# A change to a kernel

A Trainium2 kernel in raw Bass. Each change is traced through the code before it is run; then its result is given, and at the end why.

## The inputs

From the reference program:

~~~python
kernel_name = 'mk_flamingo_gated_d1_seqx_r4_5f5b74'
~~~

The reference program's inputs, by name, type and shape:

~~~text
x: float32 [4, 512, 512]
ctx_2048: float32 [4, 1024, 512]
g_xattn: float32 [1]
g_ffn: float32 [1]
L0_xattn_Wq: float32 [512, 512]
L0_xattn_bq: float32 [512]
L0_xattn_Wkv: float32 [512, 1024]
L0_xattn_bkv: float32 [1024]
L0_xattn_Wp: float32 [512, 512]
L0_xattn_bp: float32 [512]
L0_ffn_w1: float32 [2048, 512]
L0_ffn_b1: float32 [2048]
L0_ffn_ln_g: float32 [2048]
L0_ffn_ln_b: float32 [2048]
L0_ffn_w2: float32 [512, 2048]
L0_ffn_b2: float32 [512]
~~~

## The kernel

This version passes the check below. Parts that the changes do not touch are left out, as marked.

~~~python
from contextlib import ExitStack
import numpy as np
import concourse.bass as bass
from concourse import mybir
F32 = mybir.dt.float32
BF16 = mybir.dt.bfloat16
FP16 = mybir.dt.float16
U16 = mybir.dt.uint16
U8 = mybir.dt.uint8
ALU = mybir.AluOpType
ACT = mybir.ActivationFunctionType
AX_X = mybir.AxisListType.X
# ... lines 13 to 15 left out
CT = C // P
# ... lines 17 to 29 left out
UNITS = H * QT
# ... lines 31 to 78 left out
def project_queries(nc, t, kept, next_loads):
    with ExitStack() as stack:
# ... lines 81 to 132 left out
        QPER = 6
# ... lines 134 to 140 left out
        with nc.Block() as block:
# ... lines 142 to 233 left out
            def _(dve):
# ... lines 235 to 237 left out
                def step(g, s):
# ... lines 239 to 242 left out
                    done = QPER * (g - 4)
                    if live(g - 4, QT):
                        after(dve, q_ready, g - 3)
                        after(dve, q_math, done)
# ... lines 247 to 252 left out
                    if live(g - 4, QT):
                        dve.wait_ge(q_math, done + 1)
# ... lines 255 to 261 left out
                    if live(g - 4, QT):
                        dve.wait_ge(q_math, done + 2)
# ... lines 264 to 266 left out
                    if live(g - 4, QT):
                        dve.wait_ge(q_math, done + 3)
# ... lines 269 to 274 left out
                    if live(g - 4, QT):
                        dve.wait_ge(q_math, done + 4)
                        dve.tensor_copy(sq_tiles[:, :, ds(g - 4, 1)].rearrange("p h a -> p (h a)"), small[:, 1, :])
                        dve.reciprocal(small[:, 2, :], small[:, 1, :]).then_inc(q_math, 1)
                        dve.wait_ge(q_math, done + 5)
                        dve.scalar_tensor_tensor(heads(scaled[r][:, :]), heads(raw[r][:, :]), QK_SCALE, per_head(small[:, 2, :]),
                                                 ALU.mult, ALU.mult).then_inc(q_math, 1)
                        dve.wait_ge(q_math, done + 6)
# ... lines 283 to 318 left out
def project_keys_values(nc, t, kept, wk, bk, wv, bp, gates, weights_in, gates_in, ctx_in, ctx_loaded, w_in, w_loaded, k_first, q_first):
    with ExitStack() as stack:
# ... lines 321 to 368 left out
        NPER = 5
# ... lines 370 to 378 left out
        with nc.Block() as block:
# ... lines 380 to 541 left out
            def _(dve):
# ... lines 543 to 551 left out
                def step(g):
                    if live(g - 1, KT):
                        r = (g - 1) % 2
                        done = NPER * (g - 1)
                        dve.wait_ge(k_ready, g)
                        after(dve, kq_ready, g - 2)
                        after(dve, kv_math, done)
                        dve.tensor_tensor(raw[r][:, :], ps_k[r][:, :], bk[:, :], ALU.add).then_inc(kv_math, 1)
                        dve.wait_ge(kv_math, done + 1)
                        dve.tensor_reduce(small[r][:, 0, :], heads(raw[r][:, :]), AX_X, ALU.max,
                                          apply_absolute_value=True).then_inc(kv_math, 1)
                        dve.wait_ge(kv_math, done + 2)
                        dve.tensor_scalar(small[r][:, 1, :], small[r][:, 0, :], 1.0 / 127.0, 1e-8, ALU.mult, ALU.max).then_inc(kv_math, 1)
                        dve.wait_ge(kv_math, done + 3)
                        dve.reciprocal(small[r][:, 2, :], small[r][:, 1, :]).then_inc(kv_math, 1)
                        dve.wait_ge(kv_math, done + 4)
# ... lines 568 to 593 left out
def attend_and_finish(nc, t, kept, o_sum, den, wp, bp, head_area, stored):
    with ExitStack() as stack:
# ... lines 596 to 666 left out
        PAIRS = QT // 2
# ... lines 668 to 749 left out
        early, late = head_areas
# ... lines 751 to 757 left out
        ln_g = late[:, 0:INNER]
        squares = late[:, INNER:HEAD_AREA].bitcast(BF16)
# ... lines 760 to 775 left out
        def pair_of(r):
            return (2 * r, 2 * r + 1) if 0 <= r < PAIRS else ()
        def both(tensor, r):
            return tensor[:, 2 * r:2 * r + 2]
        LAST, APART = PAIRS - 1, 2 * PAIRS - 5
        def out_bank(i):
            return ps_v if i >= APART and i % 2 else ps_o
        with nc.Block() as block:
            @block.sync
            def _(sp):
# ... lines 786 to 853 left out
                for r in range(1, PAIRS + 3):
# ... lines 855 to 861 left out
                    for i in pair_of(r - 2):
# ... lines 863 to 866 left out
                    for i in pair_of(r - 3):
# ... lines 868 to 871 left out
            def _(pe):
# ... lines 873 to 883 left out
                def weigh(r):
                    h = r // QT
                    if r % QT == 0:
                        pe.wait_ge(v_turned[h % 2], 16 * (h // 2 + 1))
                    pe.wait_ge(probs_ready, r * PIECES + PIECES)
                    after(pe, o_kept, r)
                    for k in range(KT):
                        last = pe.matmul(ps_o[:, 0:D], probsT[r % C_BUFS][:, k, :],
                                         v_head[h % 2][:, k * D:(k + 1) * D], start=(k == 0), stop=(k == KT - 1))
                    last.then_inc(pv_ready, 1)
                def turn_out(i):
                    pe.wait_ge(out_scaled, i + 1)
                    after(pe, out_kept, i)
                    after(pe, x_ready, min(i, 2))
                    for k in range(CT):
                        last = pe.transpose(ps_in[:, k, :], out_now[i % 2][:, k * P:(k + 1) * P], kept["ident32"][:, :])
                    last.then_inc(out_turned, 1)
                def project(i, first=0, stop=CT):
                    if first == 0:
                        if i == 0:
                            pe.wait_ge(wp_ready, CT)
                        pe.wait_ge(out_kept, i + 1)
                        after(pe, x_ready, i)
                    for k in range(first, stop):
                        last = pe.matmul(mixed_bank(i), outT[:, k, :], wp[:, k, :], start=(k == 0), stop=(k == CT - 1))
                    if stop == CT:
                        last.then_inc(proj_ready, 1)
                def early_work(i, k):
                    if k is None:
                        turn_out(i)
                    else:
                        project(i, k, k + 1)
                def step(g, s):
# ... lines 917 to 919 left out
                    for j in range(NCH):
# ... lines 921 to 924 left out
                                last = pe.matmul(buffer[:, x:x + 512], q_head[slot][:, at:at + P],
                                                 k_head[slot][:, STARTS[j] + x:STARTS[j] + x + 512], start=True, stop=True)
                            last.then_inc(scores_ready, 1)
                        if j == 0 and live(g, UNITS) and chunk_of(g):
                            value_chunk(*chunk_of(g))
                        elif j == 0 and live(g, UNITS):
                            if (g, j) in EARLY_PE:
                                early_work(*EARLY_PE[g, j])
                            elif live(g - V_LAG, UNITS):
                                keep_clock(g - 1, slot, at, 3)
                        if j == 1 and live(g - V_LAG, UNITS):
                            weigh(g - V_LAG)
                        if j == 2 and live(g - V_LAG, UNITS):
                            if (g, j) in EARLY_PE:
                                early_work(*EARLY_PE[g, j])
                            else:
                                keep_clock(g, slot, at, 3)
                for g in range(UNITS):
                    step(g, g % UNROLL)
                def turn_ints(i):
                    pe.wait_ge(upped_1_ready, i + 1)
                    pe.wait_ge(parts_ready, i // 2 + 1)
                    after(pe, ints_kept, i)
                    for k in range(CT):
                        pe.transpose(ps_n[:, k, :], upped_1[i % 2][:, k * P:(k + 1) * P], kept["ident16"][:, :])
                    pe.transpose(ps_n[0:NINE, CT, :].bitcast(BF16), inv_parts[i // 2 % 2][:, i % 2, :],
                                 kept["identb"][:, :]).then_inc(ints_turned, 1)
                def first_product(i):
                    pe.wait_ge(ints_kept, i + 1)
                    if i == 0:
                        pe.wait_ge(b1_loaded, 16)
                        pe.wait_ge(scaled_ready, UNITS * NCH)
                    for half in range(HALVES):
                        after(pe, silu_ready, HALVES * (i - 1) + half + 1)
                        for j in range(half * FF_HALF, (half + 1) * FF_HALF, C):
                            bank = ps_h[half][:, j - half * FF_HALF:j - half * FF_HALF + C]
                            for k in range(CT):
                                pe.matmul(bank, ints_1[i % 2][:, k, :], kept["w1T"][:, k, j:j + C], start=(k == 0), stop=False)
                            last = pe.matmul(bank, inv_T[i % 2][:, :], b1_rows[:, j:j + C], start=False, stop=True)
                        last.then_inc(h_ready, 1)
                def sum_weights():
                    pe.wait_ge(o_kept, UNITS)
                    for k in range(IT):
                        last = pe.matmul(ps_o[0:P // 2, :], ones[:, 0:P // 2], kept["w2T"][:, k, :], start=(k == 0), stop=(k == IT - 1))
                    last.then_inc(sums_ready, 1)
                def second_product(i):
                    pe.wait_ge(sum_math, 3)
                    pe.wait_ge(ints_2_turned[i % TURN_BUFS], 16 * (i // TURN_BUFS + 1))
                    bank = out_bank(i)
                    if i == APART:
                        pe.wait_ge(out_kept, QT)
                    else:
                        after(pe, result_ready, i if i < APART else i - 1)
                    pe.matmul(bank[:, :], less[:, :], sum_parts, start=True, stop=False)
                    for k in range(IT):
                        last = pe.matmul(bank[:, :], turned[i % TURN_BUFS][:, k, :], kept["w2T"][:, k, :], start=False, stop=(k == IT - 1))
                    last.then_inc(out_ready, 1)
                pe.wait_ge(fin_const, 2)
                weigh(UNITS - 5)
                for i in pair_of(0):
# ... lines 985 to 1007 stand in the diff
                    act.wait_ge(chunk_done, chunk_index(group, j, CT - 1) + 1)
                    if j == 0:
                        act.wait_ge(ints_ready, 4 * group)
                    act.activation(values[:, j * BLOCK:(j + 1) * BLOCK], ps_v[:, :], ACT.Identity,
                                   bias=kept["bv"][:, group:group + 1], scale=1.0).then_inc(block_kept, 1)
                def quantise_values(group, i):
                    cols = slice(i * QUARTER, (i + 1) * QUARTER)
                    if i == 0:
                        after(act, scale_math, 3 * group)
                        if group:
                            for slot in range(2):
                                act.wait_ge(v_turned[slot], 16 * 2 * group)
                    act.activation(values[:, cols], values[:, cols], ACT.Identity,
                                   bias=round_up[:, 0:1], scale=kept["v_inv"][:, group:group + 1]).then_inc(v_upped, 1)
                    act.wait_ge(v_upped, 4 * group + i + 1)
                    act.activation(value_ints[:, cols], values[:, cols], ACT.Copy, bias=-ROUND).then_inc(ints_ready, 1)
                def keep_heads(r):
                    act.wait_ge(pv_ready, r + 1)
                    act.copy(o_sum[:, (r % QT) * C + (r // QT) * D:(r % QT) * C + (r // QT + 1) * D],
                             ps_o[:, 0:D]).then_inc(o_kept, 1)
                def exponentials(g):
                    u = g % S_BUFS
                    act.wait_ge(row_ready, g + 1)
                    if live(g - R_BUFS, UNITS):
                        act.wait_ge(pairs_turned[g % T_BUFS], (g // T_BUFS) * 16)
                    act.activation(pairs[g % R_BUFS][:, :].bitcast(U8).rearrange("p (c two) -> p two c", two=2),
                                   scaled[u][:, :].rearrange("p (two c) -> p two c", two=2), ACT.Exp,
                                   bias=bias_row[:, u:u + 1], scale=-1.0, accum_out=den[:, g:g + 1]).then_inc(pairs_ready, 1)
                def scale_weights(k):
                    if k == 0:
                        act.wait_ge(wp_loaded, 16)
                        act.wait_ge(scale_math, 3 * (GROUPS - 1))
                    act.activation(wp[:, k, :], wp[:, k, :], ACT.Copy, scale=kept["sv"][:, k:k + 1]).then_inc(wp_ready, 1)
                def keep_out(i):
                    act.wait_ge(out_turned, i + 1)
                    after(act, proj_ready, i)
                    act.copy(outT, ps_in).then_inc(out_kept, 1)
                def silu(i):
                    if i == 0:
                        act.wait_ge(pairs_ready, UNITS)
                    after(act, upped_2_ready, i - ROW_BUFS + 1)
                    for half in range(HALVES):
                        act.wait_ge(h_ready, HALVES * i + half + 1)
                        act.activation(rows[i % ROW_BUFS][:, half * FF_HALF:(half + 1) * FF_HALF], ps_h[half], ACT.Silu,
                                       scale=step_1[:, i:i + 1]).then_inc(silu_ready, 1)
                def gelu(i):
                    act.wait_ge(silu_ready, HALVES * (i + 1))
                    act.activation(rows[i % ROW_BUFS], rows[i % ROW_BUFS], ACT.Gelu,
                                   accum_out=h_sum[:, i:i + 1]).then_inc(gelu_ready, 1)
                def deviate(i):
                    act.wait_ge(mean_ready, i + 1)
                    after(act, dev_ready if i % 2 else y_sq_ready, i)
                    act.activation(squares, rows[i % ROW_BUFS], ACT.Square, bias=mean_neg[:, i:i + 1],
                                   accum_out=dev[:, i:i + 1]).then_inc(dev_ready, 1)
                def square(i):
                    act.wait_ge(y_ready, i + 1)
                    if i % 2:
                        act.wait_ge(y_sq_ready, i)
                    elif i == 2 * LAST:
                        act.wait_ge(dev_ready, QT)
                    act.activation(squares, rows[i % ROW_BUFS], ACT.Square, accum_out=y_sq[:, i:i + 1]).then_inc(y_sq_ready, 1)
                def centre(i):
                    act.wait_ge(mean_less_ready, i + 1)
                    after(act, upped_1_ready, i - 1)
                    act.activation(centred[i % 2], slot(i), ACT.Identity, bias=mean_less[:, i:i + 1], scale=1.0).then_inc(centred_ready, 1)
                def keep_ints(i):
                    act.wait_ge(ints_turned, i + 1)
                    after(act, h_ready, HALVES * (i - 1))
                    act.activation(ints_1[i % 2][:, :, :], ps_n[:, 0:CT, :], ACT.Copy, bias=-UP16S)
                    act.copy(inv_T[i % 2][:, :], ps_n[0:NINE, CT, :].bitcast(BF16)).then_inc(ints_kept, 1)
                act.wait_ge(const, 1)
                for g in range(UNITS):
                    if g < V_FIRST:
                        quantise_values(0, 2 * g)
                        quantise_values(0, 2 * g + 1)
                    if chunk_of(g) and chunk_of(g)[2] == CT - 1:
                        keep_values(*chunk_of(g)[0:2])
                    i = (g % GROUP_UNITS - INTS_AT) // 2
                    if g % 2 == 0 and 0 <= i < 4 and g // GROUP_UNITS + 1 < GROUPS:
                        quantise_values(g // GROUP_UNITS + 1, i)
                    if live(g - O_LAG, UNITS):
                        keep_heads(g - O_LAG)
                    if g in WP_SCALE:
                        scale_weights(WP_SCALE.index(g))
                    if g == 246:
                        keep_out(0)
                    if g == 250:
                        keep_out(1)
                    if g == 251:
                        centre(0)
                    if g == 254:
                        centre(1)
                    if g == UNITS - 1:
                        keep_ints(0)
                    exponentials(g)
                keep_ints(1)
                for r in range(1, PAIRS + 3):
                    mixed, fed, normed = pair_of(r), pair_of(r - 1), pair_of(r - 2)
                    if r == 1:
                        keep_heads(UNITS - 4)
                    if mixed:
                        keep_out(mixed[0])
                    if fed:
                        silu(fed[0])
                    if r == 1:
# ... lines 1113 to 1126 stand in the diff
                    else:
                        for i in fed:
                            gelu(i)
                        if r == 1:
                            keep_heads(UNITS - 1)
                        if fed:
                            deviate(fed[0])
                        if mixed:
                            centre(mixed[1])
                        if fed:
                            deviate(fed[1])
                    for i in mixed:
                        keep_ints(i)
            @block.gpsimd
            def _(pool):
                def lowest(g):
                    u = g % S_BUFS
                    pool.wait_ge(scaled_ready, (g + 1) * NCH)
                    after(pool, row_ready, g)
                    pool.tensor_scalar(low_row[:, :], low[u][:, 0:1], low[u][:, 1:2], low[u][:, 2:3],
                                       ALU.min, ALU.min).then_inc(low_ready, 1)
                    pool.wait_ge(low_ready, g + 1)
                    pool.tensor_scalar(bias_row[:, u:u + 1], low_row[:, :], 1.0, LOG255, ALU.mult, ALU.add).then_inc(row_ready, 1)
                def unpack_half(g, parity):
                    b = g % T_BUFS
                    pool.wait_ge(pairs_turned[b], (g // T_BUFS + 1) * 16)
                    after(pool, pv_ready, g - C_BUFS + 1)
                    bytes_now = pairsT[b][:, :, :].rearrange("p k q -> p (k q)").bitcast(U8)
                    pool.tensor_copy(probsT[g % C_BUFS][:, parity * HALF:(parity + 1) * HALF, :].rearrange("p k q -> p (k q)"),
                                     bytes_now.rearrange("p (n two) -> p two n", two=2)[:, parity, :]).then_inc(probs_ready, 1)
                def unpack(g):
                    for parity in range(PIECES):
                        unpack_half(g, parity)
                def scale_out(i):
                    pool.wait_ge(p_step_ready, 2 if i < EARLY_TILES else 4)
                    pool.wait_ge(o_kept, min(UNITS - QT + i + 1, UNITS))
                    if i == 0:
                        pool.wait_ge(scores_ready, (UNITS - QT) * NCH)
                    after(pool, out_turned, i - 1)
                    pool.tensor_tensor(heads(out_now[i % 2]), heads(slot(i)), steps[:, :, i:i + 1].to_broadcast([P, H, D]),
                                       ALU.mult).then_inc(out_scaled, 1)
                def negate_mean(i):
                    pool.wait_ge(mv_ready, i + 1)
                    pool.tensor_scalar(mean_less[:, i:i + 1], mv[:, i, 0:1], -1.0, 0.0, ALU.mult, ALU.add).then_inc(mean_less_ready, 1)
                def invert_sd(r):
                    pool.tensor_scalar(both(var, r), mv[:, 2 * r:2 * r + 2, 1], 1.0 + EPS, EPS * EPS, ALU.mult, ALU.add).then_inc(var_ready, 1)
                    pool.wait_ge(var_ready, r + 1)
                    pool.tensor_tensor(both(rstd_1, r), both(var, r), power[:, :], ALU.pow).then_inc(rstd_1_ready, 1)
                def split_inverse(r):
                    parts = inv_parts[r % 2]
                    def third(a):
                        return parts[:, :, 3 * a:3 * a + 3]
                    whole = both(step_1_inv, r).unsqueeze(2)
                    rest = [inv_rest[:, a, :].unsqueeze(2) for a in range(2)]
                    done = 4 * r
                    pool.wait_ge(row_1_math, PER_1 * (r + 1))
                    after(pool, ints_turned, 2 * (r - 1))
                    pool.tensor_copy(third(0), whole.to_broadcast([P, 2, 3])).then_inc(inv_math, 1)
                    pool.wait_ge(inv_math, done + 1)
                    pool.tensor_tensor(rest[0], whole, parts[:, :, 0:1], ALU.subtract).then_inc(inv_math, 1)
                    pool.wait_ge(inv_math, done + 2)
                    pool.tensor_copy(third(1), rest[0].to_broadcast([P, 2, 3])).then_inc(inv_math, 1)
                    pool.wait_ge(inv_math, done + 3)
                    pool.tensor_tensor(rest[1], rest[0], parts[:, :, 3:4], ALU.subtract).then_inc(inv_math, 1)
                    pool.wait_ge(inv_math, done + 4)
# ... lines 1192 to 1195 left out
                def mean(i):
                    pool.wait_ge(gelu_ready, i + 1)
                    pool.tensor_tensor(mean_neg[:, i:i + 1], h_sum[:, i:i + 1], inv_n[:, :], ALU.mult).then_inc(mean_ready, 1)
                def invert_dev(r):
                    pool.wait_ge(dev_ready, 2 * r + 2)
                    pool.tensor_scalar(both(dev_mean, r), both(dev, r), 1.0 / INNER, EPS, ALU.mult, ALU.add).then_inc(dev_mean_ready, 1)
                    pool.wait_ge(dev_mean_ready, r + 1)
                    pool.tensor_tensor(both(rstd_2, r), both(dev_mean, r), power[:, :], ALU.pow).then_inc(rstd_2_ready, 1)
                def invert_dev_alone(i):
                    pool.wait_ge(dev_ready, i + 1)
                    pool.tensor_scalar(dev_mean[:, i:i + 1], dev[:, i:i + 1], 1.0 / INNER, EPS, ALU.mult, ALU.add).then_inc(dev_mean_ready, 1)
                    pool.wait_ge(dev_mean_ready, i - LAST + 1)
                    pool.tensor_tensor(rstd_2[:, i:i + 1], dev_mean[:, i:i + 1], power[:, 0:1], ALU.pow).then_inc(rstd_2_ready, 1)
                def invert_rms(r):
                    pool.wait_ge(y_sq_ready, 2 * r + 2)
                    pool.tensor_scalar(both(y_mean, r), both(y_sq, r), 1.0 / INNER, EPS, ALU.mult, ALU.add).then_inc(y_mean_ready, 1)
                    pool.wait_ge(y_mean_ready, r + 1)
                    pool.tensor_tensor(both(rms, r), both(y_mean, r), power[:, :], ALU.pow).then_inc(rms_ready, 1)
                def invert_rms_alone(i):
                    pool.wait_ge(y_sq_ready, i + 1)
                    pool.tensor_scalar(y_mean[:, i:i + 1], y_sq[:, i:i + 1], 1.0 / INNER, EPS, ALU.mult, ALU.add).then_inc(y_mean_ready, 1)
                    pool.wait_ge(y_mean_ready, i - LAST + 1)
                    pool.tensor_tensor(rms[:, i:i + 1], y_mean[:, i:i + 1], power[:, 0:1], ALU.pow).then_inc(rms_ready, 1)
                steps = den[:, :].rearrange("p (h i) -> p h i", i=QT)
                pool.memset(power[:, :], -0.5)
                pool.memset(ones[:, :], 1.0)
                pool.memset(less[:, :], -UP16S).then_inc(fin_const, 1)
                pool.memset(inv_n[:, :], -1.0 / INNER).then_inc(fin_const, 1)
                for g in range(UNITS - 1):
                    lowest(g)
                    if live(g - C_LAG, UNITS):
                        unpack(g - C_LAG)
                    if g == 244:
                        scale_out(0)
                    if g == 246:
                        scale_out(1)
                    if g == 249:
                        negate_mean(0)
                    if g == 253:
                        negate_mean(1)
                        invert_sd(0)
                lowest(UNITS - 1)
                unpack_half(UNITS - 3, 0)
                split_inverse(0)
                scale_out(2)
                unpack_half(UNITS - 3, 1)
                unpack(UNITS - 2)
                scale_out(3)
                unpack(UNITS - 1)
                for r in range(1, PAIRS + 2):
                    mixed, fed, normed = pair_of(r), pair_of(r - 1), pair_of(r - 2)
                    if mixed:
                        negate_mean(mixed[0])
                        if r + 1 < PAIRS:
                            scale_out(2 * r + 2)
                    if r >= 3 and fed:
                        pool.wait_ge(y_ready, 2 * r - 2)
                        for i in fed:
                            add_bias_2(i)
                    if r - 2 == LAST:
                        for i in normed:
                            invert_rms_alone(i)
                    elif normed:
                        invert_rms(r - 2)
                    for i in fed:
                        mean(i)
                        if r - 1 == LAST:
                            invert_dev_alone(i)
                    if mixed:
                        negate_mean(mixed[1])
                        invert_sd(r)
                        if r + 1 < PAIRS:
                            scale_out(2 * r + 3)
                        split_inverse(r)
                    if fed and r - 1 != LAST:
                        invert_dev(r - 1)
                    if r == 1:
                        pool.wait_ge(pv_ready, UNITS)
                        pool.memset(sum_parts, 0.0).then_inc(fin_const, 1)
                    if r == 2:
                        pool.wait_ge(b2_loaded, 16)
                        pool.tensor_scalar(b2, b2, gate_tanh[:, 1:2], 0.0, ALU.mult, ALU.add).then_inc(gated_ready, 1)
                        pool.wait_ge(gated_ready, 1)
                        for i in range(4):
                            add_bias_2(i)
            @block.vector
            def _(dve):
                dve.memset(round_up[:, :], ROUND).then_inc(const, 1)
                def add_mixed(i):
                    dve.wait_ge(x_loaded[i % X_BUFS], 16 * (i // X_BUFS + 1))
                    dve.wait_ge(proj_ready, i + 1)
                    dve.scalar_tensor_tensor(slot(i), mixed_bank(i), gate_tanh[:, 0:1], x_in[i % X_BUFS],
                                             ALU.mult, ALU.add).then_inc(x_ready, 1)
                    dve.wait_ge(x_ready, i + 1)
                    dve.bn_stats(stats[:, i % 2, :], slot(i)).then_inc(stats_ready, 1)
                    dve.wait_ge(stats_ready, i + 1)
                    dve.bn_aggr(mv[:, i, :], stats[:, i % 2, :]).then_inc(mv_ready, 1)
                def largest(i):
                    dve.wait_ge(centred_ready, i + 1)
                    dve.tensor_reduce(row_1[:, 0, i:i + 1], centred[i % 2], AX_X, ALU.max,
                                      apply_absolute_value=True).then_inc(max_ready, 1)
                def step_first(r):
                    done = PER_1 * r
                    part = [row_1[:, n, 2 * r:2 * r + 2] for n in range(5)]
                    dve.wait_ge(rstd_1_ready, r + 1)
                    dve.wait_ge(max_ready, 2 * r + 2)
                    dve.tensor_tensor(part[1], part[0], both(rstd_1, r), ALU.mult).then_inc(row_1_math, 1)
                    dve.wait_ge(row_1_math, done + 1)
                    dve.tensor_scalar(part[2], part[1], 1e-5, None, ALU.max).then_inc(row_1_math, 1)
                    dve.wait_ge(row_1_math, done + 2)
                    dve.tensor_scalar(both(step_1, r), part[2], w_part[:, 0:1], None, ALU.mult).then_inc(row_1_math, 1)
                    dve.reciprocal(part[3], part[2]).then_inc(row_1_math, 1)
                    dve.wait_ge(row_1_math, done + 4)
                    dve.reciprocal(both(step_1_inv, r), both(step_1, r)).then_inc(row_1_math, 1)
                    dve.scalar_tensor_tensor(part[4], part[3], 127.0, both(rstd_1, r), ALU.mult, ALU.mult).then_inc(row_1_math, 1)
                    dve.wait_ge(row_1_math, done + 6)
                def quantise_first(i):
                    after(dve, ints_turned, i - 1)
                    dve.tensor_scalar(upped_1[i % 2], centred[i % 2], row_1[:, 4, i:i + 1], UP16S,
                                      ALU.mult, ALU.add).then_inc(upped_1_ready, 1)
                def centre_row(i):
                    row = rows[i % ROW_BUFS]
                    dve.wait_ge(dev_ready, i + 1)
                    dve.scalar_tensor_tensor(row, row, mean_neg[:, i:i + 1], ln_g, ALU.add, ALU.mult).then_inc(u_ready, 1)
                def scale_row(i):
                    row = rows[i % ROW_BUFS]
                    dve.wait_ge(rstd_2_ready, i // 2 + 1 if i < 2 * LAST else i - LAST + 1)
                    dve.wait_ge(u_ready, i + 1)
                    dve.scalar_tensor_tensor(row, row, rstd_2[:, i:i + 1], ln_b, ALU.mult, ALU.add).then_inc(y_ready, 1)
                def normalise(i):
                    centre_row(i)
                    scale_row(i)
                def largest_2(i):
                    dve.wait_ge(y_ready, i + 1)
                    dve.tensor_reduce(y_max[:, i:i + 1], rows[i % ROW_BUFS], AX_X, ALU.max,
                                      apply_absolute_value=True).then_inc(y_max_ready, 1)
                def step_rows(first, stop, order, rms_done):
                    done = PER_2 * order
# ... lines 1334 to 1337 left out
                    dve.wait_ge(row_2_math, done + 1)
                    dve.tensor_scalar(part[1], part[0], 1e-5, None, ALU.max).then_inc(row_2_math, 1)
                    dve.wait_ge(row_2_math, done + 2)
                    dve.reciprocal(part[2], part[1]).then_inc(row_2_math, 1)
                    dve.tensor_scalar(step_2[:, first:stop], part[1], w2_step[:, 0:1], None, ALU.mult).then_inc(row_2_math, 1)
                    dve.wait_ge(row_2_math, done + 4)
                    dve.scalar_tensor_tensor(part[3], part[2], 127.0, rms[:, first:stop], ALU.mult, ALU.mult).then_inc(row_2_math, 1)
                    dve.wait_ge(row_2_math, done + 5)
                def step_second(r):
                    step_rows(2 * r, 2 * r + 2, r, r + 1)
                def step_second_alone(i):
                    step_rows(i, i + 1, i - LAST, i - LAST + 1)
                def quantise_second(i):
                    if i >= 2:
                        dve.wait_ge(ints_2_turned[(i - 2) % TURN_BUFS], 16 * ((i - 2) // TURN_BUFS + 1))
                    dve.tensor_scalar(upped_2[i % 2], rows[i % ROW_BUFS], row_2[:, 3, i:i + 1], UP16S,
                                      ALU.mult, ALU.add).then_inc(upped_2_ready, 1)
                def result(i):
                    dve.wait_ge(xb2_ready, i + 1)
                    dve.wait_ge(out_ready, i + 1)
                    dve.scalar_tensor_tensor(slot(i), out_bank(i)[:, :], step_2[:, i:i + 1], slot(i), ALU.mult, ALU.add).then_inc(result_ready, 1)
                def scale_group(group):
                    dve.wait_ge(block_kept, block_index(group + 1, 0))
                    dve.tensor_reduce(v_largest[:, :], values[:, :], AX_X, ALU.max,
                                      apply_absolute_value=True).then_inc(scale_math, 1)
                    dve.wait_ge(scale_math, 3 * (group - 1) + 1)
                    dve.tensor_scalar(kept["sv"][:, group:group + 1], v_largest[:, :], 1.0 / 127.0, 1e-8, ALU.mult, ALU.max).then_inc(scale_math, 1)
                    dve.wait_ge(scale_math, 3 * (group - 1) + 2)
                    dve.reciprocal(kept["v_inv"][:, group:group + 1], kept["sv"][:, group:group + 1]).then_inc(scale_math, 1)
                def invert_steps(first, stop):
                    steps = den[:, :].rearrange("p (h i) -> p h i", i=QT)[:, :, first:stop]
                    done = 0 if first == 0 else 2
                    dve.wait_ge(pairs_ready, UNITS - QT + stop)
                    dve.reciprocal(steps, steps).then_inc(p_step_ready, 1)
                    dve.wait_ge(p_step_ready, done + 1)
                    dve.tensor_scalar(steps, steps, 1e-8, None, ALU.max).then_inc(p_step_ready, 1)
                for g in range(UNITS):
                    if g == 246:
                        invert_steps(0, EARLY_TILES)
                    if g == 250:
                        add_mixed(0)
                    if g == 253:
                        largest(0)
                    if g == 254:
                        add_mixed(1)
                    if g % GROUP_UNITS == SCALE_AT and g // GROUP_UNITS + 1 < GROUPS:
                        scale_group(g // GROUP_UNITS + 1)
                    u = g % S_BUFS
                    after(dve, pairs_ready, g - S_BUFS + 1)
                    for j in range(NCH):
                        dve.wait_ge(scores_ready, g * NCH + (j + 1))
                        dve.tensor_scalar(scaled[u][:, STARTS[j]:STARTS[j] + WIDTHS[j]], scores[(g * NCH + j) % 2][:, 0:WIDTHS[j]],
                                          kept["nsq"][:, g:g + 1], None, ALU.mult, ALU.min,
                                          accum_out=low[u][:, j:j + 1]).then_inc(scaled_ready, 1)
                largest(1)
                step_first(0)
                for i in pair_of(0):
                    quantise_first(i)
                invert_steps(EARLY_TILES, QT)
                for r in range(1, LAST + 2):
                    mixed, normed, done = pair_of(r), pair_of(r - 2), pair_of(r - 3)
                    for i in normed:
                        if i == 0:
                            dve.wait_ge(norm_loaded, 32)
                        normalise(i)
                    if mixed:
                        add_mixed(mixed[0])
                    for i in normed:
                        largest_2(i)
                    if normed:
                        step_second(r - 2)
                    for i in normed:
# ... lines 1410 to 1419 stand in the diff
                            quantise_first(i)
                    if done:
                        result(done[1])
                    if r == 2:
                        dve.wait_ge(fin_const, 3)
                        dve.wait_ge(sums_ready, 1)
                        dve.tensor_copy(sum_hi, ps_o[0:P // 2, :]).then_inc(sum_math, 1)
                        dve.wait_ge(sum_math, 1)
                        dve.tensor_copy(sum_parts[0:1, :], sum_hi[0:1, :]).then_inc(sum_math, 1)
                        dve.tensor_tensor(sum_parts[D:D + 1, :], ps_o[D:D + 1, :], sum_hi[D:D + 1, :], ALU.subtract).then_inc(sum_math, 1)
                older, (one, other) = pair_of(LAST - 1), pair_of(LAST)
                normalise(one)
                largest_2(one)
                centre_row(other)
                step_second_alone(one)
                quantise_second(one)
                result(older[0])
                scale_row(other)
                largest_2(other)
                result(older[1])
                step_second_alone(other)
                quantise_second(other)
                result(one)
                result(other)
def gated_layer(nc, x, ctx_2048, g_xattn, g_ffn, L0_xattn_Wq, L0_xattn_bq, L0_xattn_Wkv, L0_xattn_bkv, L0_xattn_Wp, L0_xattn_bp,
                L0_ffn_w1, L0_ffn_b1, L0_ffn_ln_g, L0_ffn_ln_b, L0_ffn_w2, L0_ffn_b2, out):
    t = {
        "x": x, "ctx_2048": ctx_2048, "g_xattn": g_xattn, "g_ffn": g_ffn,
        "L0_xattn_Wq": L0_xattn_Wq, "L0_xattn_bq": L0_xattn_bq, "L0_xattn_Wkv": L0_xattn_Wkv, "L0_xattn_bkv": L0_xattn_bkv,
        "L0_xattn_Wp": L0_xattn_Wp, "L0_xattn_bp": L0_xattn_bp,
        "L0_ffn_w1": L0_ffn_w1, "L0_ffn_b1": L0_ffn_b1, "L0_ffn_ln_g": L0_ffn_ln_g, "L0_ffn_ln_b": L0_ffn_ln_b,
        "L0_ffn_w2": L0_ffn_w2, "L0_ffn_b2": L0_ffn_b2, "out": out,
        "k_rows": nc.dram_tensor("k_rows", (KEYS, KEY_ROW), BF16, kind="Internal").ap(),
        "q_ints": nc.dram_tensor("q_ints", (H, D, ROWS), BF16, kind="Internal").ap(),
        "b1_rows": nc.dram_tensor("b1_rows", (9, INNER), BF16, kind="Internal").ap(),
        "ctx_T": nc.dram_tensor("ctx_T", (KEY_BLOCKS, P, CT, BLOCK), F32, kind="Internal").ap(),
        "xb": nc.dram_tensor("xb", (4, 512, C), F32, kind="Internal").ap(),
        "terns": nc.dram_tensor("terns", (KT, P, C), BF16, kind="Internal").ap(),
    }
    with ExitStack() as stack:
        c = Core(nc, stack, "layer")
        kept = keep_alloc(c)
        o_sum = c.sb("o_sum", [P, ROWS // P * C], F32)
        den = c.sb("den", [P, UNITS], F32)
        wp = c.sb("wp", [P, CT, C], F32)
        bp = c.sb("bp", [P, C], F32)
        gates = c.sb("gates", [P, 2], F32)
        stored = c.sem("stored")
        head_stack = stack.enter_context(ExitStack())
        first = Core(nc, head_stack, "first")
        head_area = first.sb("head_area", [P, HEAD_AREA], F32)
        k_first, q_first = head_views(head_area)
        with ExitStack() as kv_stack:
            kv = Core(nc, kv_stack, "kv_weights")
            wk = kv.sb("wk", [P, CT, C], F32)
            bk = kv.sb("bk", [P, C], F32)
            ctx_in = [kv.sb(f"ctx_in{i}", [P, C], F32) for i in range(IN_BUFS)]
            w_in = [kv.sb(f"w_in{i}", [P, C], F32) for i in range(IN_BUFS)]
            kv_loaded = kv.sem("loaded")
            gates_in = kv.sem("gates_in")
# ... lines 1480 to 1516 left out
~~~

## The check

Each version is built for the chip and then run in the instruction-level simulator with its race detector on. The run must end, and the outputs must be finite and agree with the reference within bounds. A version can fail by a data race, a semaphore race, a deadlock, NaN or inf, wrong values, a read of memory that it has not written, or a refusal by the build. The simulator fills memory that was never written with NaN and refuses most reads of bytes that still belong to an earlier tile.

## Change 1, to the kernel above

~~~diff
--- before.py
+++ after.py
@@ -985,23 +985,35 @@
                     turn_ints(i)
                 for r in range(1, PAIRS + 3):
                     mixed, fed, done = pair_of(r), pair_of(r - 1), pair_of(r - 3)
-                    for i in range(2):
-                        if mixed:
-                            turn_out(mixed[i])
-                        if r == 1:
-                            weigh(UNITS - 4 + 2 * i)
-                        if fed:
-                            first_product(fed[i])
-                        if mixed:
-                            project(mixed[i])
-                        if r == 1:
-                            weigh(UNITS - 3 + 2 * i)
-                    if r == 2:
-                        sum_weights()
-                    for i in done:
-                        second_product(i)
-                    for i in mixed:
-                        turn_ints(i)
+                    if mixed and done:
+                        first_product(fed[0])
+                        project(mixed[0])
+                        turn_out(mixed[1])
+                        second_product(done[0])
+                        project(mixed[1])
+                        first_product(fed[1])
+                        second_product(done[1])
+                    else:
+                        for i in range(2):
+                            if mixed and (i or r == 1):
+                                turn_out(mixed[i])
+                            if r == 1:
+                                weigh(UNITS - 4 + 2 * i)
+                            if fed:
+                                first_product(fed[i])
+                            if mixed:
+                                project(mixed[i])
+                            if r == 1:
+                                weigh(UNITS - 3 + 2 * i)
+                        if r == 2:
+                            sum_weights()
+                        for i in done:
+                            second_product(i)
+                    if mixed:
+                        turn_ints(mixed[0])
+                        if r + 1 < PAIRS:
+                            turn_out(2 * r + 2)
+                        turn_ints(mixed[1])
             @block.scalar
             def _(act):
                 def keep_values(group, j):
@@ -1113,14 +1125,22 @@
                         keep_heads(UNITS - 3)
                     for i in normed:
                         square(i)
+                    late = bool(mixed and pair_of(r - 3))
                     if mixed:
                         keep_out(mixed[1])
                         centre(mixed[0])
-                    if fed:
+                    if fed and not late:
                         silu(fed[1])
                     if r == 1:
                         keep_heads(UNITS - 2)
-                    if r - 1 == LAST:
+                    if late:
+                        gelu(fed[0])
+                        deviate(fed[0])
+                        centre(mixed[1])
+                        silu(fed[1])
+                        gelu(fed[1])
+                        deviate(fed[1])
+                    elif r - 1 == LAST:
                         for i in fed:
                             gelu(i)
                             deviate(i)
@@ -1410,10 +1430,10 @@
                         quantise_second(i)
                     if mixed:
                         add_mixed(mixed[1])
-                        largest(mixed[0])
                     if done:
                         result(done[0])
                     if mixed:
+                        largest(mixed[0])
                         largest(mixed[1])
                         step_first(r)
                         for i in mixed:
~~~

### Trace

**1. The hunks.**
- PE, `r` loop. For `mixed and done` the order becomes `first_product(fed[0])`, `project(mixed[0])`, `turn_out(mixed[1])`, `second_product(done[0])`, `project(mixed[1])`, `first_product(fed[1])`, `second_product(done[1])`. `turn_out(2r+2)` moves to the end of the previous trip, between the two `turn_ints`. Touches `ps_in`, `ps_o`, `ps_h`, `ps_n`, `outT`, and the semaphores `out_turned`, `proj_ready`, `h_ready`, `out_ready`, `ints_turned`.
- ACT. With `late = bool(mixed and pair_of(r - 3))` the order becomes `gelu(fed[0])`, `deviate(fed[0])`, `centre(mixed[1])`, `silu(fed[1])`, `gelu(fed[1])`, `deviate(fed[1])`. Touches `rows`, `squares`, `centred`, and `gelu_ready`, `dev_ready`, `silu_ready`, `centred_ready`.
- DVE. `largest(mixed[0])` moves behind `result(done[0])`. Touches `row_1`, `centred`, `slot`, `ps_o`.
- The Pool block is not in the diff.

**2. Sizes.** `UNITS` is at least 255, from `g == 254` inside `range(UNITS)`. `QT`, `ROW_BUFS` and `mixed_bank` stand in lines left out. The names suffice: `mixed` is tiles 2r, 2r+1, `fed` is 2r-2, 2r-1, `normed` is 2r-4, 2r-3, `done` is 2r-6, 2r-5. The new branches first run at r = 3 if `PAIRS` exceeds 3. `"xb": (4, 512, C)` with tiles of 128 rows points to 16 tiles and 8 pairs, so r = 3 to 7.

**3. Is every `turn_out` issued once and in order?** At r = 1 the else branch gives `turn_out(2)`, since `(i or r == 1)` holds, then `turn_out(3)`; the tail gives `turn_out(4)`. At r = 2, `pair_of(-1)` is empty, so the else branch skips tile 4, issues 5, and the tail issues 6. At r = 3 the new branch issues 7 and the tail 8. On the last pair `r + 1 < PAIRS` is false and nothing further is issued. The sequence has no gap and no repeat.

**4. Can the early `turn_out(4)` overwrite `ps_in` or stall PE?** It waits `out_scaled` 5, `out_kept` 4 and `x_ready` 2. `out_kept` 4 is `keep_out(3)`, the reader of `ps_in`, on ACT at r = 1 ahead of `keep_ints(2)`. `scale_out(4)` on Pool at r = 1 follows only `negate_mean(2)`, which needs `add_mixed(2)`, which needs `project(2)`, already issued. `after(pe, out_kept, i)` closes the `ps_in` question.

**5. Is `outT`, a single buffer, safe?** At r = 3, `project(6)` waits `out_kept` 7 and `keep_out(7)` waits `proj_ready` 7, that is `project(6)` finished. `project(7)` waits `out_kept` 8. Writes and reads alternate under these two semaphores.

**6. Does the earlier `second_product(0)` at r = 3 meet a live `ps_o`?** It waits `sum_math` 3, so both DVE reads of the `sum_weights` output are finished, and `ints_2_turned[0]`, fed by `quantise_second(0)` of DVE trip 2. `second_product(1)` waits `result_ready` 1. That `result(0)` on DVE stands behind `add_mixed(7)`, which needs `project(7)`; PE issues `project(7)` before `second_product(1)`. No cycle there. Whether `mixed_bank` shares `ps_o` stands in lines left out.

**7. DVE: may `result(done[0])` precede `largest(mixed[0])`?** The two work on different tiles, 0 and 6. `result(0)` waits `out_ready` 1, from a PE instruction that now precedes `project(7)`. `largest(6)` waits `centred_ready` 7. The counts of `max_ready` stay in order: 7 then 8.

**8. ACT at r = 3, by hand.** `mixed` = (6, 7), `fed` = (4, 5), `normed` = (2, 3), `done` = (0, 1). `late` is true.
- `keep_out(6)`, `silu(4)`, `square(2)`, `square(3)`, `keep_out(7)`, `centre(6)`. The last waits `mean_less_ready` 7.
- `gelu(4)` waits `silu_ready` HALVES*5, which `silu(4)` supplies. `gelu_ready` becomes 5.
- `deviate(4)` waits `mean_ready` 5, from Pool's `mean(4)`, and `y_sq_ready` 4, from `square(3)`.
- `centre(7)`: `act.wait_ge(mean_less_ready, i + 1)`, so it needs 8.
- Only then `silu(5)` and `gelu(5)`, which would bring `gelu_ready` to 6.

**9. Who brings `mean_less_ready` to 8?** Its only increment is in Pool's `negate_mean`. Tiles 0 and 1 run inside the `g` loop, tiles 2 to 5 in trips 1 and 2; these give 6. At r = 3 Pool issues `negate_mean(mixed[0])`, tile 6, giving 7. After `scale_out(8)`, `add_bias_2` and `invert_rms(1)` comes
`for i in fed: mean(i)`, and only afterwards `negate_mean(mixed[1])`, tile 7.
`mean(5)` starts with `pool.wait_ge(gelu_ready, i + 1)`, that is 6.

Could Pool pass this wait? `gelu_ready` is incremented once per `gelu`, at its only place; after tiles 0 to 4 it stands at 5. `gelu(5)` is behind `centre(7)` on ACT. `centre(7)` needs `negate_mean(7)`, which is behind `mean(5)` on Pool. `mean(5)` needs `gelu(5)`. The circle is closed.

**10. Might a queue let the later work overtake?** The Trainium skill's page on PSUM states that the ScalarE, VectorE and GpSimdE queues are strict FIFO. The semaphore waits are in each engine's program, so `gelu(5)` cannot pass ACT's blocked `centre(7)`, nor `negate_mean(7)` Pool's blocked `mean(5)`. No timing changes this.

**11. Why did trips 1 and 2 not meet it?** There `late` is false, so the else branch runs `for i in fed: gelu(i)` before `centre(mixed[1])`. At r = 2 `gelu_ready` reaches 4 before `centre(5)`, Pool passes `mean(3)`, and `negate_mean(5)` follows. The old order did the same at r = 3; the change moved `gelu(fed[1])` behind the centre while Pool kept its order.

**12. What else stalls.** `keep_ints(6)` is never reached on ACT, so PE blocks on `ints_kept`. `largest(7)` on DVE waits for ever on `centred_ready` 8. Tiles from 6 onward are never finished.

**13. Weighing.** The PE reordering and the DVE move close by their semaphores, apart from the unprinted bank choice of `mixed_bank`. The cycle between ACT's `centre(7)` and Pool's `mean(5)` at r = 3 rests on printed lines, apart from `PAIRS` exceeding 3, and holds on every schedule. No race or wrong operand was found that would be met earlier. The forecast is that the run stops with ACT waiting on `mean_less_ready` 8 and Pool waiting on `gelu_ready` 6.

Verdict before the run: it deadlocks (chance of passing: 2 in 100).

### Result

The version deadlocked.

~~~text
DeadlockException: Deadlock detected!
simulate(): machine quiescent with 10 timeline(s) still parked — deadlock:
  Core 0: ACT waits for PL, PL waits for ACT.
  Core 0: ACT is stuck at I-19946 (EventSemaphore, just before kernel.py:1084): att_mean_less_ready (Sem223) is 7 and must be >= 8. PL I-23126 (TensorScalarPtr, kernel.py:1190) would add 1, but comes 1 instruction after I-23124, where PL is stuck; 8 more instructions would add to it.
  Core 0: PL is stuck at I-23124 (TensorTensor, kernel.py:1218): att_gelu_ready (Sem237) is 5 and must be >= 6. ACT I-19954 (Activation, kernel.py:1067) would add 1, but comes 7 instructions after I-19946, where ACT is stuck; 10 more instructions would add to it.
  Core 0: PE is stuck at I-17738 (EventSemaphore, just before kernel.py:949): att_upped_1_ready (Sem231) is 6 and must be >= 7. DVE I-25357 (TensorScalarPtr, kernel.py:1334) would add 1, but comes 9 instructions after I-25343, where DVE is stuck; 9 more instructions would add to it.
  Core 0: DVE is stuck at I-25343 (TensorReduce, kernel.py:1315): att_centred_ready (Sem226) is 7 and must be >= 8. ACT I-19947 (Activation, kernel.py:1084) would ad
~~~

## Trying a fix

Step 9 found this circle: ACT I-19946 is `centre(7)`, with `att_mean_less_ready` at 7 and 8 needed; PL I-23124 is `mean(5)`, with `att_gelu_ready` at 5 and 6 needed. Pool must issue `negate_mean(mixed[1])` between the two means, which keeps ACT's new order.

~~~diff
--- before.py
+++ after.py
@@ -1280,8 +1280,11 @@
                     for i in fed:
                         mean(i)
+                        if r >= 3 and mixed and i == fed[0]:
+                            negate_mean(mixed[1])
                         if r - 1 == LAST:
                             invert_dev_alone(i)
                     if mixed:
-                        negate_mean(mixed[1])
+                        if r < 3:
+                            negate_mean(mixed[1])
                         invert_sd(r)
                         if r + 1 < PAIRS:
~~~

At r = 3 `mean(4)` frees `deviate(4)`, and `negate_mean(7)` needs only `add_mixed(7)`, which DVE had already passed. `centre(7)` then runs, followed by `gelu(5)` and `mean(5)`. The increments keep their order and number, and `invert_sd(3)` still follows the `mv_ready` wait. PE had already reached `turn_ints(6)`, so its new order is largely exercised. The remaining risk is a fault in later trips or in lines left out. Chance of passing: 88 in 100.

The patched version passed the check.

The patched version passed, so the run bears out the circle and its cure; it was not run on a chip. The patch adds no increment and drops no wait. It gives up no part of the change. "Pool must issue `negate_mean(mixed[1])` between the two means" is too strong: by the printed lines, ahead of `for i in fed:` would also break the circle, since `add_mixed(7)` needs neither mean. That place was not run.

## Why change 1 failed

The deciding rule, that a queue does not reorder around a blocked wait, comes from the Trainium skill's PSUM page: the ScalarE, VectorE and GpSimdE queues are strict FIFO. Before the change, `for i in fed:` `gelu(i)` stood ahead of `centre(mixed[1])` on ACT, so Pool's order did no harm. A chip would therefore hang on the same circle (not run).

The trace in hindsight. Steps 8 and 9 decided it by closing the circle; step 10 showed that FIFO queues leave no escape.

Step 12 is false in "so PE blocks on `ints_kept`": `turn_ints(6)` waits first on `upped_1_ready`, and the message shows PE stuck there, because `quantise_first(6)` lies behind DVE's `largest(7)`. Its DVE wait, on `centred_ready`, is right. Its last sentence understates the stall: `result(1)` also stands behind `largest(7)` on DVE, so every tile from 1 onward is left without its result.

Step 4 names only `negate_mean(2)` before `scale_out(4)` and omits that function's own waits, such as `out_turned` 3.

Steps 2 and 6 rest on left-out lines for `QT`, which sets `PAIRS`, and for `mixed_bank`. The patched version keeps the PE and DVE reorderings, and the simulator reported no fault in them.

To carry over. When one engine's calls are reordered within a loop trip, take each wait that has moved ahead of an increment and walk the producer engine's unchanged program order up to the awaited increment: an earlier wait there closes a cycle if its count can be reached only by an increment that now stands behind the moved wait, whether directly or through a third engine. A wait whose count is already reached does no harm.
